# A change to a kernel

A Trainium2 kernel in raw Bass. Each change is traced through the code before it is run; then its result is given, and at the end why.

## The inputs

The reference program's inputs, by name, type and shape:

~~~text
x: float32 [32, 64, 1024]
itok_B_0_15: int32 [32]
L0_cond_weights: float32 [16, 64, 64]
L0_ffn_w_gate: float32 [8, 341, 128]
L0_ffn_w_up: float32 [8, 341, 128]
L0_ffn_w_down: float32 [8, 128, 341]
~~~

## The kernel

This version passes the check below. Parts that the changes do not touch are left out, as marked.

~~~python
import itertools
from contextlib import ExitStack
import concourse.bass as bass
from concourse import mybir
ALU = mybir.AluOpType
ACT = mybir.ActivationFunctionType
F32 = mybir.dt.float32
F16 = mybir.dt.float16
BF16 = mybir.dt.bfloat16
I32 = mybir.dt.int32
AX = mybir.AxisListType
P = 128
TOK = 256
SUB = TOK // P
TRIPLES = [(1, 2, 3), (1, 4, 5), (1, 7, 6), (2, 4, 6), (2, 5, 7), (3, 4, 7), (3, 6, 5)]
GAM = (1, -1, 1, 1)
TAU = (-1, 1, -1, -1)
G2 = (-1, 1)
T2 = (-1, 1)
def octonion_signs():
    s = {(0, 0): 1}
    for i in range(1, 8):
        s[0, i] = 1
        s[i, 0] = 1
        s[i, i] = -1
    for a, b, c in TRIPLES:
        for x, y in ((a, b), (b, c), (c, a)):
            s[x, y] = 1
            s[y, x] = -1
    return [[s[i ^ k, i] for i in range(8)] for k in range(8)]
RHO = (1, 1, 1, 1, 1, 1, 1, -1)
KAPPA = (1, 1, 1, -1, 1, 1, 1, 1)
F_SIGN = {(0, 0): (1, 1, -1, 1), (0, 1): (1, -1, -1, -1), (1, 0): (-1, 1, 1, -1), (1, 1): (1, 1, -1, -1)}
def parity(n):
    return -1 if bin(n).count("1") % 2 else 1
def weight(*terms):
    return tuple(sorted(terms))
def plan():
    e = octonion_signs()
    part, q, pr, r = {}, {}, {}, {}
    for K in range(4):
        for p in range(4):
            a, b, c, d = e[K][p], e[K][p + 4], e[K + 4][p], e[K + 4][p + 4]
            A = K ^ p
            B = A + 4
# ... lines 46 to 53 left out
    for a in range(2):
        for b in range(2):
            X, Y = part[2 * a, 2 * b], part[2 * a, 2 * b + 1]
            Z, W = part[2 * a + 1, 2 * b], part[2 * a + 1, 2 * b + 1]
# ... lines 58 to 65 left out
    for K in range(4):
        for h in range(2):
            total = {}
            def add(w, f, i):
                for j, s in w:
                    total[j, i] = total.get((j, i), 0) + s * f
            def add_s(w, f, p):
                add(w, f, p)
                add(w, f * TAU[p], p + 4)
# ... lines 75 to 100 left out
def build(nc, x, cond, cond_w, w_gate, w_up, w_down, out, count):
    NB, C, D = x.shape
    NQ = w_gate.shape[1]
    NT = NB * C // TOK
    BPT = TOK // C
    assert D == 8 * P and 2 * C == P and w_gate.shape == w_up.shape == w_down.shape == (P, NQ, 8, P)
    CHUNKS = [(K, w) for w in range(NQ) for K in range(4)]
    NC = len(CHUNKS)
    NU = NC // 2
    NR = 2 * NQ
    NOP = 14
    THIRD, LAST = NQ - 1, count // 8 // P - (NQ - 1) * P
    ROWS = (P, P, LAST)
    C3 = 4 * THIRD
    TOP_Y = float(2 ** 14)
    TOP_H = float(2 ** 14)
    SQRT_SHIFT = float(2 ** 64)
    Y_AFTER = {1: 0, 2: 1, 3: 2, 4: 3}
    NORM_AFTER = 5
    Y_AT_FIRST = {(1, 1): 0, (2, 1): 1, (3, 0): 2, (3, 1): 3}
    NORM_AT_FIRST = (4, 1)
    TERN_AFTER = {1: (1, 1), 3: (0, 2), 6: (1, 2)}
    TABLE_AFTER = {0: (0, 1), 2: (1, 1), 5: (0, 2), 6: (1, 2)}
    DOWN_AFTER = {0: 0, 4: 1, 7: 2}
    SCALES_AFTER_FIRST = 4
    Z_HI_AFTER = {5: 0, 7: 1}
    Z_LO_AFTER = {5: 0}
    Z_AFTER_FIRST = {8: 0, 9: 1, 10: 2, 11: 3}
    CORR_AFTER = range(2, NC)
    MIX_AT = [(c // 2, c % 2) for c in range(11, 23)]
    Y_PIECES = [slice(0, 4), slice(4, 8), slice(8, 14)]
    NY = len(Y_PIECES)
    wq, wpr, wr = plan()
    corr = down_plan()
    def both(j, a, b):
        return weight((j, a), (j + 4, b))
# ... lines 137 to 140 left out
    slots = {w: n for n, w in enumerate(order)}
    assert set(slots) == {w[0] for w in [*wr.values(), *wpr.values()]} | set(wq.values())
    NSLOT = len(slots)
    NBUILD = 8
    xr = x.rearrange("b c t -> (b c) t")
    outr = out.rearrange("b c t -> (b c) t")
    with ExitStack() as ctx:
        def sb(name, shape, dt):
            return ctx.enter_context(nc.sbuf_tensor(name, shape, dt))
        def sem(name):
            return ctx.enter_context(nc.semaphore(name))
# ... lines 152 to 156 left out
        y_f = sb("y_f", [P, NOP, TOK], F32)
        y_sq = sb("y_sq", [P, 8, TOK], BF16)
        h_op = sb("h_op", [P, NC, 2, 2, TOK], F16)
        z_op = sb("z_op", [P, NR, 2, 4, TOK], F16)
        h_f = sb("h_f", [P, NC, 2, TOK], F32)
        h_pairs = sb("h_pairs", [P, 2, 2, TOK], F32)
        z_f = sb("z_f", [P, 4, TOK], F32)
        x_in = sb("x_in", [P, SUB, D], F32)
        o_sb = sb("o_sb", [P, SUB, D], F32)
        cond_bd = sb("cond_bd", [P, SUB, P], F32)
        q_sb = sb("q_sb", [P, 2, TOK], F32)
        pu_sb = sb("pu_sb", [P, 2, 2, TOK], F32)
        p_sb, u_sb = pu_sb[:, 0], pu_sb[:, 1]
        odd_gu_sb = sb("odd_gu_sb", [P, 2 * SUB, 2, LAST], F32)
        ud_sb = sb("ud_sb", [P, SUB, 2, 2, P], F32)
# ... lines 172 to 179 left out
        ps = ctx.enter_context(nc.psum_tensor("ps", [P, 8, 512], F32))
        h_op_f32 = h_op[:].rearrange("p a b c t -> p (a b c t)").bitcast(F32)
        z_op_f16 = z_op[:].rearrange("p a b c t -> p (a b c t)")
        raw_n = 8 * P
        def of_window(ap, n):
            return ap[:, n * raw_n:(n + 1) * raw_n].rearrange("p (j o) -> p j o", j=8)
        raw = [[of_window(h_op_f32, 2 * w + m) for w in range(NQ)] for m in range(2)]
        tern = [[of_window(z_op_f16, 2 * w + m) for w in range(NQ)] for m in range(2)]
# ... lines 188 to 192 left out
        def col(n, w=1):
            return small[:, n:n + w]
# ... lines 195 to 198 left out
        minus_half = [col(13), col(14), col(15)]
        bound_scale, up_top, down_top, warm = col(16), col(17), col(18), col(19)
        def of_tile(T, n):
            return col(24 + 16 * (T % 2) + n)
        def y_norm2(T):
            return of_tile(T, 0)
        def y_pow(T):
            return of_tile(T, 1)
        def y_down(T):
            return of_tile(T, 2)
        def y_up(T):
            return of_tile(T, 3)
        def h_bound(T):
            return of_tile(T, 4)
        def h_pow(T):
            return of_tile(T, 5)
        def h_up(T):
            return of_tile(T, 6)
        def gate_scale(T):
            return of_tile(T, 7)
        def up_scale(T):
            return of_tile(T, 8)
        def down_scale(T):
            return of_tile(T, 9)
        Q_BANK, Y_BANK = 6, 7
        def bank_r(s, m):
            return ps[:, 3 * s + m, :].rearrange("p (h t) -> p h t", h=2)
        def bank_pr(s):
            return ps[:, 3 * s + 2, :].rearrange("p (m t) -> p m t", m=2)
        bank_q = ps[:, Q_BANK, :].rearrange("p (m t) -> p m t", m=2)
        def bank_y(T, r):
            n = [Y_BANK, 0, 1, 2][r] if T == 0 else Y_BANK
            return ps[:, n, :].rearrange("p (i t) -> p i t", i=2)
        W3 = 2 * LAST
        def bank_own3(c, s):
            return ps[:, 3 * (c % 2) + 1 + s, 0:2 * W3].rearrange("p (h r) -> p h r", h=2)
        def bank_pr3(c, s):
            return ps[:, 3 * (c % 2) + 1 + s, 2 * W3:3 * W3]
        bank_q3 = ps[:, Q_BANK, 0:SUB * W3].rearrange("p (s r) -> p s r", s=SUB)
        q3_sb = q_sb[:].rearrange("p m t -> p (m t)")[:, 0:SUB * W3].rearrange("p (s r) -> p s r", s=SUB)
        pu_flat = pu_sb[:].rearrange("p a m t -> p (a m t)")
        p3_sb = pu_flat[:, 0:SUB * W3].rearrange("p (s r) -> p s r", s=SUB)
        even_gu = pu_flat[:, SUB * W3:3 * SUB * W3].rearrange("p (a m r) -> p a m r", a=2 * SUB, m=2)
        def gu3(c):
            return odd_gu_sb[:] if c % 2 else even_gu
        def turned_bank(c):
            n = Y_BANK if c == NC - 2 else 3 * (c % 2)
            return ps[0:LAST, n, :].rearrange("p (h t) -> p h t", h=2)
        def h_bank(c):
            return turned_bank(c) if c >= C3 else bank_r(c % 2, 0)
        bank_norm = ps[:, Y_BANK, 0:TOK]
        def totals(m):
            return ps[:, Y_BANK, TOK:TOK + 1] if m == 2 else ps[:, 3 + m, 0:NQ]
        bank_mix = ps[:, Y_BANK, :].rearrange("p (r o) -> p r o", r=4)
        def down_banks(s):
            return {"c0": ps[:, 3 * s, :].rearrange("p (k o) -> p k o", k=4),
                    "c1": ps[:, 3 * s + 1, :].rearrange("p (k o) -> p k o", k=4),
                    "u0": ps[:, 3 * s + 2, :].rearrange("p (r h o) -> p r h o", r=2, h=2),
                    "u1": ps[:, Q_BANK + s, :].rearrange("p (r h o) -> p r h o", r=2, h=2)}
        gate_loaded = [sem(f"gate_loaded_{w}") for w in range(NQ)]
        up_loaded = [sem(f"up_loaded_{w}") for w in range(NQ)]
        down_loaded = sem("down_loaded")
        idx_loaded = sem("idx_loaded")
        cond_loaded = sem("cond_loaded")
        x_loaded = sem("x_loaded")
        residual_loaded = [sem(f"residual_loaded_{s}") for s in range(SUB)]
        out_stored = [sem(f"out_stored_{s}") for s in range(SUB)]
        ones_set = sem("ones_set")
        ident_set = sem("ident_set")
        cond_zeroed = sem("cond_zeroed")
        abs_summed = sem("abs_summed")
        abs_summed_dve = sem("abs_summed_dve")
        totals_ready = sem("totals_ready")
        total_ready = sem("total_ready")
        scale_ready = sem("scale_ready")
        fixed_scales = sem("fixed_scales")
        compared = sem("compared")
        tern_ready = [sem("gate_tern_ready"), sem("up_tern_ready"), sem("down_tern_ready")]
# ... lines 277 to 279 left out
        down_u_ready = sem("down_u_ready")
        y_done = sem("y_done")
        y_copied = sem("y_copied")
        y_squared = sem("y_squared")
        y_summed = sem("y_summed")
        norm_done = sem("norm_done")
        scales_set = sem("scales_set")
        y_hi_ready = sem("y_hi_ready")
        y_ready = sem("y_ready")
        q_done = sem("q_done")
        q_copied = sem("q_copied")
        pr_done = sem("pr_done")
        gate_done = sem("gate_done")
        up_done = sem("up_done")
        p_ready = sem("p_ready")
        g_ready = sem("g_ready")
        u_ready = sem("u_ready")
# ... lines 297 to 311 left out
        ud_ready = sem("ud_ready")
        wd_ready = sem("wd_ready")
        c_added = sem("c_added")
        w_added = sem("w_added")
        o_mixed = sem("o_mixed")
        o_ready = sem("o_ready")
        NS = 10
        z_dve = h_f[:, NC - 4:NC, 1, :]
        def last_rounds(T):
            ks = range(NR - 2, NR)
            return ks if T + 1 < NT else ks[::-1]
        def z_of(k):
            return (z_dve if k == NR - 1 else z_f)[0:ROWS[k // 2]]
# ... lines 325 to 348 left out
        MIXES = [(w, h, v) for w in range(NQ) for h, v in F_SIGN]
        assert len(MIXES) == len(MIX_AT)
        wd_last = ps[:, 0:2, :].rearrange("p k (r h o) -> p k r h o", r=2, h=2)
        def last_back(dve, r0):
            o = o_sb[:, 1, :].rearrange("p (h a b o) -> p h a b o", h=2, a=2, b=2)
            terms = wd_last[:, :, r0]
            even = o[:, :, :, 0, :]
            assert all(RHO[k] > 0 for k in (0, 1, 2, 3, 4, 5, 6)) and RHO[7] < 0
            dve.tensor_tensor(even, even, terms.rearrange("p k h o -> p h k o"), ALU.add)
            sign = parity(r0)
            for dst, src, f in ((o[:, 0, :, 1, :], terms[:, :, 0], sign), (o[:, 1, 0, 1, :], terms[:, 0, 1], sign),
                                (o[:, 1, 1, 1, :], terms[:, 1, 1], -sign)):
                last = dve.tensor_tensor(dst, dst, src, ALU.add if f > 0 else ALU.subtract)
            return last
        def back_to_outputs(eng, s, r0):
            o = o_sb[:, s, :].rearrange("p (h a b o) -> p h a b o", h=2, a=2, b=2)
            for h in range(2):
                for k0 in range(2):
                    signs = [RHO[4 * h + 2 * k1 + k0] * parity(k0 & r0) for k1 in range(2)]
                    k1_runs = [(slice(0, 2), signs[0])] if signs[0] == signs[1] else [
                        (slice(k1, k1 + 1), signs[k1]) for k1 in range(2)]
                    for k1, sign in k1_runs:
                        dst = o[:, h, k1, k0, :]
                        last = eng.tensor_tensor(dst, dst, wd_sb[:, s, k1, r0, h, :],
                                                 ALU.add if sign > 0 else ALU.subtract)
            return last
        def back(eng, T, s):
            n = SUB * T + s
            eng.wait_ge(c_added, n + 1)
            eng.wait_ge(wd_ready, n + 1)
            back_to_outputs(eng, s, 0).then_inc(w_added, 1)
            eng.wait_ge(w_added, n + 1)
            back_to_outputs(eng, s, 1).then_inc(o_ready, 1)
        def load_one_cond(eng, T, b):
            h = b % 2
            which = eng.value_load(idx_sb[0:1, T * BPT + b:T * BPT + b + 1], min_val=0, max_val=cond_w.shape[0] - 1)
            eng.dma_start(cond_bd[C * h:C * h + C, b // 2, C * h:C * h + C],
                          cond_w[bass.ds(which, 1), :, :].rearrange("a c d -> (a c) d")).then_inc(cond_loaded, 16)
        block = ctx.enter_context(nc.Block())
        @block.sync
        def _(sp):
            def load_x(T):
                if T > 0:
                    sp.wait_ge(y_done, 4 * T)
                sp.dma_start(x_in[:], xr[T * TOK:(T + 1) * TOK, :].rearrange("(s p) t -> p s t", p=P)
                             ).then_inc(x_loaded, 16)
            def load_cond(T):
                for b in range(BPT):
                    load_one_cond(sp, T, b)
            def rows(T, s):
                return slice(T * TOK + s * P, T * TOK + (s + 1) * P)
            def load_residual(T, s):
                if T > 0:
                    sp.wait_ge(out_stored[s], 16 * T)
                sp.dma_start(o_sb[:, s, :], xr[rows(T, s), :]).then_inc(residual_loaded[s], 16)
            def store(T, s):
                sp.wait_ge(o_ready, SUB * T + s + 1)
                sp.dma_start(outr[rows(T, s), :], o_sb[:, s, :]).then_inc(out_stored[s], 16)
            sp.dma_start(idx_sb[:], cond.rearrange("(a b) -> a b", a=1)).then_inc(idx_loaded, 16)
            load_x(0)
            sp.wait_ge(idx_loaded, 16)
            sp.wait_ge(cond_zeroed, 1)
            for b in range(BPT // 2):
                load_one_cond(sp, 0, b)
            for w in range(NQ):
                sp.dma_start(raw[1][w], w_up[:, w]).then_inc(up_loaded[w], 16)
            sp.dma_start(raw_down_at, w_down.rearrange("p w j o -> p (w j o)")).then_inc(down_loaded, 16)
            load_x(1)
            load_cond(1)
            sp.wait_ge(down_mixed, len(MIXES))
            sp.wait_ge(down_c_ready, NQ * len(corr))
            for s in range(SUB):
                load_residual(0, s)
            for T in range(NT):
                if T + 2 < NT:
                    load_x(T + 2)
                    load_cond(T + 2)
                if T + 1 < NT:
                    for s in range(SUB):
                        store(T, s)
                        load_residual(T + 1, s)
            store(NT - 1, 0)
            for h in range(2):
                cols = slice(h * D // 2, (h + 1) * D // 2)
                sp.wait_ge(c_added, SUB * NT + h)
                sp.dma_start(outr[rows(NT - 1, 1), cols], o_sb[:, 1, cols]).then_inc(out_stored[1], 16)
            for s in range(SUB):
                sp.wait_ge(out_stored[s], 16 * (NT + s))
        @block.gpsimd
        def _(pool):
            pool.memset(ones[:], 1.0).then_inc(ones_set, 1)
            pool.memset(cond_bd[:], 0.0).then_inc(cond_zeroed, 1)
            pool.memset(ones_bf[:], 1.0).then_inc(ones_set, 1)
            pool.memset(ident[:], 0.0).then_inc(ones_set, 1)
            pool.memset(minus_ident[:], 0.0).then_inc(ones_set, 1)
            pool.memset(ident_f32[:], 0.0).then_inc(ones_set, 1)
            pool.wait_ge(ones_set, 5)
            for dst, value in ((ident, 1.0), (minus_ident, -1.0), (ident_f32, 1.0)):
                pool.affine_select(out=dst[:], in_=dst[:], compare_op=ALU.not_equal, fill=value, base=0,
                                   pattern=[[-1, P]], channel_multiplier=1).then_inc(ident_set, 1)
            def signed_add(dst, a, b, sign):
                return pool.tensor_tensor(dst, a, b, ALU.add if sign > 0 else ALU.subtract)
            def sum_y(T):
                pool.wait_ge(y_copied, 4 * T + 4)
                if T > 0:
                    pool.wait_ge(y_ready, NY * T)
                for lo, hi in ((0, 1), (1, 2), (2, 4)):
                    signed_add(y_f[:, 8 + lo:8 + hi], y_f[:, lo:hi], y_f[:, 4 + lo:4 + hi], TAU[lo]
                               ).then_inc(y_summed, 1)
                pool.wait_ge(y_summed, 5 * T + 3)
                for b in range(2):
                    signed_add(y_f[:, 12 + b], y_f[:, 8 + 2 * b], y_f[:, 9 + 2 * b], T2[b]
                               ).then_inc(y_summed, 1)
            assert TAU[2] == TAU[3]
            def round_of_z(T, k):
                n = (NR - 1) * T + k
                pool.wait_ge(h_copied, NC * T + 4 * (k // 2) + 4)
                if n > 0:
                    pool.wait_ge(z_ready, n)
                pair_up(signed_add, k, h_pairs).then_inc(pairs_ready, 1)
                pool.wait_ge(pairs_ready, n + 1)
                if k > 0:
                    pool.wait_ge(z_lo_ready, NR * T + k)
                elif T > 0:
                    pool.wait_ge(z_lo_ready, NR * T)
                z, pairs = z_of(k), h_pairs[0:ROWS[k // 2]]
                signed_add(z[:, 0:2], pairs[:, 0], pairs[:, 1], 1)
                signed_add(z[:, 2:4], pairs[:, 0], pairs[:, 1], -1).then_inc(z_ready, 1)
            pool.wait_ge(slots_built[0], NBUILD)
            sum_y(0)
            for T in range(NT):
                if T > 0:
                    for s in range(SUB):
                        back(pool, T - 1, s)
                if T == 0:
                    pool.wait_ge(slots_built[1], NQ * NBUILD)
                    for k in range(4):
                        round_of_z(T, k)
                    sum_y(1)
                    round_of_z(T, 4)
                    continue
                round_of_z(T, 0)
                if T + 1 < NT:
                    sum_y(T + 1)
                for k in range(1, NR - 1):
                    round_of_z(T, k)
            back(pool, NT - 1, 0)
        @block.scalar
        def _(act):
            def copy_y(T, r):
                act.wait_ge(y_done, 4 * T + r + 1)
                if T > 0:
                    act.wait_ge(y_ready, NY * T)
                act.activation(y_f[:, 2 * r:2 * r + 2, :], bank_y(T, r), ACT.Copy).then_inc(y_copied, 1)
                if T > 0:
                    act.wait_ge(norm_done, T)
                act.activation(y_sq[:, 2 * r:2 * r + 2, :], bank_y(T, r), ACT.Square).then_inc(y_squared, 1)
            def y_hi(T):
                act.wait_ge(scales_set, NS * T + 5)
                if T > 0:
                    act.wait_ge(pr_done, NC * T)
                    act.wait_ge(up_done, NC * T)
                for i, ops in enumerate(Y_PIECES):
                    if i == NY - 1:
                        act.wait_ge(y_summed, 5 * T + 5)
                    act.activation(y_op[:, ops, 0, :], y_f[:, ops], ACT.Copy, scale=y_up(T)
                                   ).then_inc(y_hi_ready, 1)
            def split_h(T, c):
                n, s = NC * T + c, c % 2
                if c >= C3:
                    act.wait_ge(h_turned, 4 * T + c - C3 + 1)
                else:
                    act.wait_ge(h_ready, n + 1)
                if T > 0 and c == 0:
                    act.wait_ge(down_u_done, SUB * T)
                if T == 0 and c % 4 == 0:
                    act.wait_ge(tern_ready[0], c // 4 + 1)
                    act.wait_ge(tern_ready[1], c // 4 + 1)
                rows = slice(0, ROWS[c // 4])
                act.activation(h_op[rows, c, :, 0, :], h_bank(c), ACT.Copy).then_inc(h_hi_ready, 1)
                if T > 0 and c % 4 == 0:
                    act.wait_ge(pairs_ready, (NR - 1) * (T - 1) + min(2 * (c // 4) + 2, NR - 1))
                    if c == NC - 4:
                        act.wait_ge(z_lo_ready, NR * T)
                act.activation(h_f[rows, c], h_bank(c), ACT.Copy).then_inc(h_copied, 1)
            def z_hi(T, k):
                if k == NR - 1:
                    act.wait_ge(z_ready_dve, T + 1)
                else:
                    act.wait_ge(z_ready, (NR - 1) * T + k + 1)
                if T == 0 and k % 2 == 0:
                    for m in range(2):
                        act.wait_ge(slots_built[m], NBUILD * min(NQ, k + 2))
                    if k > 0:
                        act.wait_ge(tern_ready[2], NQ)
                act.activation(z_op[0:ROWS[k // 2], k, 0], z_of(k), ACT.Copy).then_inc(z_hi_ready, 1)
            def first_tile_at(c, half):
                if (c, half) in MIX_AT:
                    mix_out(MIX_AT.index((c, half)))
                if (c, half) in Y_AT_FIRST:
                    copy_y(1, Y_AT_FIRST[c, half])
            def chunk(T, c):
                n, u, s = NC * T + c, NU * T + c // 2, c % 2
                if s == 0:
                    act.wait_ge(q_done, u + 1)
                    if n > 0:
                        act.wait_ge(p_ready, n)
                    if c >= C3:
                        act.activation(q3_sb, bank_q3, ACT.Copy).then_inc(q_copied, 1)
                    else:
                        act.activation(q_sb[:], bank_q, ACT.Copy).then_inc(q_copied, 1)
                if 0 < c <= C3:
                    split_h(T, c - 1)
                if T == 0:
                    first_tile_at(c, 0)
                act.wait_ge(g_ready, n + 1)
                if c >= C3:
                    act.wait_ge(u_ready, n + 1)
                    gate = gu3(c)[:, :, 0]
                    act.activation(gate, gate, ACT.Silu, scale=gate_scale(T)).then_inc(silu_ready, 1)
                    if c > C3:
                        split_h(T, c - 1)
                    if T > 0 and c in (C3 + 1, NC - 1):
# ... lines 572 to 576 left out
            def copy_down(T, s):
                n = SUB * T + s
                act.wait_ge(down_u_done, n + 1)
                act.wait_ge(scales_set, NS * (T + 1))
                if T > 0:
                    act.wait_ge(wd_ready, n - 1)
                act.activation(ud_sb[:, s], down_banks(s)["u1"], ACT.Copy, scale=down_scale(T)).then_inc(ud_ready, 1)
            def mix_out(i):
                w, h, v = MIXES[i]
                act.wait_ge(down_mixed, i + 1)
                act.activation(down_u[:, w, v, :, h, :], bank_mix, ACT.Copy).then_inc(down_u_ready, 1)
            def sum_abs(n, src, size, dst):
                if n > 0:
                    act.wait_ge(abs_summed, n)
                act.activation(junk[:, 0:size], src, ACT.Abs, accum_out=dst).then_inc(abs_summed, 1)
            def sum_abs_of(m, w):
                act.wait_ge((gate_loaded, up_loaded)[m][w], 16)
                sum_abs(NQ * m + w, raw[m][w].rearrange("p j o -> p (j o)"), raw_n, abs_sum[m][:, w:w + 1])
# ... lines 595 to 635 left out
        def _(dve):
            def signed_add(dst, a, b, sign):
                return dve.tensor_tensor(dst, a, b, ALU.add if sign > 0 else ALU.subtract)
            def scales(m):
                dve.wait_ge(totals_ready, m + 1)
                src = totals(m)
                if m < 2:
                    dve.tensor_reduce(total[m], src, AX.X, ALU.add).then_inc(total_ready, 1)
                    dve.wait_ge(total_ready, m + 1)
                    src = total[m]
                for dst, f in ((scale[m], 1.0), (half[m], 0.5), (minus_half[m], -0.5)):
                    dve.tensor_scalar(dst, src, f / count, None, ALU.mult).then_inc(scale_ready, 1)
            def scales_of_ffn():
                dve.wait_ge(scale_ready, 6)
                dve.tensor_scalar(bound_scale, scale[0], scale[1], float(D), ALU.mult, ALU.mult).then_inc(
                    fixed_scales, 1)
                dve.tensor_scalar(up_top, scale[1], TOP_H, None, ALU.mult).then_inc(fixed_scales, 1)
            def scale_of_down():
                dve.wait_ge(scale_ready, 9)
                dve.tensor_scalar(down_top, scale[2], 0.25 / TOP_H, None, ALU.mult).then_inc(fixed_scales, 1)
            def ternary(m, w, dst, src, n):
                dve.wait_ge(scale_ready, 3 * (m + 1))
                dve.tensor_scalar(dst, src, minus_half[m], None, ALU.is_lt).then_inc(compared, 1)
                dve.wait_ge(compared, n + 1)
                dve.scalar_tensor_tensor(out=dst, in0=src, scalar=half[m], in1=dst, op0=ALU.is_gt,
                                         op1=ALU.subtract).then_inc(tern_ready[m], 1)
            def build_table(m, w):
                t, built = tern[m][w][:, :, 0:ROWS[w]], slots_built[m]
                def to(a, n):
                    return third_table[:, a:a + n, m, :] if w == THIRD else table[m][:, a:a + n, w, :]
                dve.wait_ge(tern_ready[m], w + 1)
                signed_add(to(0, 4), t[:, 0:4], t[:, 4:8], 1).then_inc(built, 1)
                signed_add(to(4, 4), t[:, 0:4], t[:, 4:8], -1).then_inc(built, 1)
                signed_add(to(14, 2), t[:, 4:7:2], t[:, 1:8:6], 1).then_inc(built, 1)
                signed_add(to(16, 2), t[:, 4:7:2], t[:, 1:8:6], -1).then_inc(built, 1)
                dve.tensor_scalar(to(18, 2), t[:, 4:8:3], 1.0, None, ALU.mult).then_inc(built, 1)
                dve.tensor_scalar(to(20, 1), t[:, 4:5], -1.0, None, ALU.mult).then_inc(built, 1)
# ... lines 673 to 675 left out
            def scales_of_tile(T):
                y_scales(T)
                h_scales(T)
                scale_down(T)
            def y_scales(T):
                n = NS * T
                dve.wait_ge(norm_done, T + 1)
                dve.tensor_reduce(y_norm2(T), bank_norm, AX.X, ALU.max).then_inc(scales_set, 1)
                dve.wait_ge(scales_set, n + 1)
# ... lines 685 to 705 left out
            def scale_down(T):
                dve.wait_ge(fixed_scales, 3)
                dve.tensor_scalar(down_scale(T), h_pow(T), down_top, None, ALU.mult).then_inc(scales_set, 1)
            def y_lo(T, pieces=range(NY)):
                dve.wait_ge(scales_set, NS * T + 5)
                for i in pieces:
                    ops = Y_PIECES[i]
                    dve.wait_ge(y_hi_ready, NY * T + i + 1)
                    dve.scalar_tensor_tensor(out=y_op[:, ops, 1, :], in0=y_f[:, ops], scalar=y_up(T),
                                             in1=y_op[:, ops, 0, :], op0=ALU.mult, op1=ALU.subtract
                                             ).then_inc(y_ready, 1)
            def h_lo(T, c):
                n, rows = NC * T + c, slice(0, ROWS[c // 4])
                dve.wait_ge(h_hi_ready, n + 1)
                dve.wait_ge(h_copied, n + 1)
                dve.tensor_tensor(h_op[rows, c, :, 1, :], h_bank(c), h_op[rows, c, :, 0, :], ALU.subtract
                                  ).then_inc(h_lo_ready, 1)
            def z_lo(T, k, i=None):
                dve.wait_ge(z_hi_ready, NR * T + (k if i is None else i) + 1)
                rows = slice(0, ROWS[k // 2])
                dve.tensor_tensor(z_op[rows, k, 1], z_of(k), z_op[rows, k, 0], ALU.subtract).then_inc(z_lo_ready, 1)
            def last_round_of_z(T):
                dve.wait_ge(h_copied, NC * (T + 1))
                dve.wait_ge(h_ready, NC * (T + 1))
                pair_up(signed_add, NR - 1, pu_sb).then_inc(pairs_ready_dve, 1)
                dve.wait_ge(pairs_ready_dve, T + 1)
                z, pairs = z_of(NR - 1), pu_sb[0:LAST]
                signed_add(z[:, 0:2], pairs[:, 0], pairs[:, 1], 1)
                signed_add(z[:, 2:4], pairs[:, 0], pairs[:, 1], -1).then_inc(z_ready_dve, 1)
            def add_p(dst, bank, m, K):
                pm = p_sb[:, m:m + 1, :]
                if GAM[K] > 0:
                    return dve.tensor_tensor(dst, bank, pm.broadcast_to([P, 2, TOK]), ALU.add)
                signed_add(dst[:, 0], bank[:, 0], p_sb[:, m], 1)
                return signed_add(dst[:, 1], bank[:, 1], p_sb[:, m], -1)
            def add_p3(c, s, K):
                dst, own, p = gu3(c), bank_own3(c, s), p3_sb[:, s]
                both = dst[:, 2 * s:2 * s + 2].rearrange("p h m r -> p h (m r)")
                if GAM[K] > 0:
                    return dve.tensor_tensor(both, own, p3_sb[:, s:s + 1].broadcast_to([P, 2, W3]), ALU.add)
                signed_add(both[:, 0], own[:, 0], p, 1)
                return signed_add(both[:, 1], own[:, 1], p, -1)
            def third_chunk(T, c):
                n, u, K = NC * T + c, NU * T + c // 2, CHUNKS[c][0]
                dve.wait_ge(q_copied, u + 1)
                dve.wait_ge(u_ready, n)
                if c == C3:
                    dve.wait_ge(h_ready, n)
                if c > C3 + 1:
                    dve.wait_ge(h_turned, 4 * T + c - C3 - 1)
                elif T > 0 and c == C3 + 1:
                    dve.wait_ge(h_turned, 4 * T)
                sign = G2[K // 2] if K % 2 else 1
                dve.wait_ge(gate_done, n + 1)
                signed_add(p3_sb[:, 0], bank_pr3(c, 0), q3_sb[:, 0], sign).then_inc(p3_ready, 1)
                dve.wait_ge(p3_ready, 4 * T + c - C3 + 1)
                add_p3(c, 0, K).then_inc(g_ready, 1)
                dve.wait_ge(up_done, n + 1)
                signed_add(p3_sb[:, 1], bank_pr3(c, 1), q3_sb[:, 1], sign).then_inc(p_ready, 1)
                dve.wait_ge(p_ready, n + 1)
                add_p3(c, 1, K).then_inc(u_ready, 1)
                if c > C3:
                    h_lo(T, c - 2)
                elif T > 0:
                    z_lo(T, 1)
                dve.wait_ge(u_ready, n + 1)
                dve.wait_ge(silu_ready, n + 1)
                gate, up = gu3(c)[:, :, 0], gu3(c)[:, :, 1]
                dve.scalar_tensor_tensor(out=gate, in0=up, scalar=up_scale(T), in1=gate, op0=ALU.mult, op1=ALU.mult
                                         ).then_inc(h_ready, 1)
            def chunk(T, c):
                if c >= C3:
                    third_chunk(T, c)
                    return
                n, u = NC * T + c, NU * T + c // 2
                K, s = CHUNKS[c][0], c % 2
                dve.wait_ge(q_copied, u + 1)
                dve.wait_ge(pr_done, n + 1)
                if n > 0:
                    dve.wait_ge(u_ready, n)
                if T > 0 and c == 0:
                    dve.wait_ge(z_ready_dve, T)
                signed_add(p_sb, bank_pr(s), q_sb[:], G2[K // 2] if K % 2 else 1).then_inc(p_ready, 1)
                if c > 0:
                    h_lo(T, c - 1)
                dve.wait_ge(p_ready, n + 1)
                dve.wait_ge(gate_done, n + 1)
                add_p(bank_r(s, 0), bank_r(s, 0), 0, K).then_inc(g_ready, 1)
                if 0 < T < NT - 1:
                    if c == NORM_AFTER + 1:
                        y_scales(T + 1)
                    if c == NORM_AFTER + 2:
                        h_scales(T + 1)
                        scale_down(T + 1)
                dve.wait_ge(up_done, n + 1)
                if n > 0:
                    dve.wait_ge(h_ready, n)
                add_p(u_sb[:], bank_r(s, 1), 1, K).then_inc(u_ready, 1)
                if c == 0:
                    dve.wait_ge(scales_set, NS * T + 9)
                dve.wait_ge(silu_ready, n + 1)
                dve.wait_ge(u_ready, n + 1)
                dve.scalar_tensor_tensor(out=bank_r(s, 0), in0=u_sb[:], scalar=up_scale(T), in1=bank_r(s, 0),
                                         op0=ALU.mult, op1=ALU.mult).then_inc(h_ready, 1)
            def add_down(T, s, halves=(0, 1)):
                n = SUB * T + s
                dve.wait_ge(scales_set, NS * (T + 1))
                dve.wait_ge(residual_loaded[s], 16 * (T + 1))
                dve.wait_ge(down_c_done, n + 1 + (halves[0] if T == NT - 1 else 0))
                o = o_sb[:, s, :].rearrange("p (h k o) -> p h k o", h=2, k=4)
                for h in halves:
                    last = dve.scalar_tensor_tensor(out=o[:, h], in0=down_banks(s)[f"c{h}"], scalar=down_scale(T),
                                                    in1=o[:, h], op0=ALU.mult, op1=ALU.add)
                last.then_inc(c_added, 1)
            def mix_down(T, s):
# ... lines 821 to 823 left out
                if T > 0:
                    dve.wait_ge(o_ready, n - 1)
                at_end = T == NT - 1 and s == 1
                if at_end:
                    dve.wait_ge(c_added, n)
                for k1 in range(2):
                    dst = wd_last[:, k1] if at_end else wd_sb[:, s, k1]
                    last = dve.scalar_tensor_tensor(out=dst, in0=down_banks(s)["u0"],
                                                    scalar=down_scale(T), in1=ud_sb[:, s], op0=ALU.mult,
                                                    op1=ALU.subtract if k1 else ALU.add)
                last.then_inc(wd_ready, 1)
            n_tern = itertools.count()
            def ternary_of(m, w):
                ternary(m, w, tern[m][w][:, :, 0:ROWS[w]], raw[m][w][:, :, 0:ROWS[w]], next(n_tern))
# ... lines 838 to 842 left out
            dve.tensor_reduce(abs_sum[1][:, NQ - 1:NQ], raw[1][NQ - 1].rearrange("p j o -> p (j o)"), AX.X, ALU.add,
                              apply_absolute_value=True).then_inc(abs_summed_dve, 1)
            scales(1)
            scales_of_ffn()
# ... lines 847 to 849 left out
            build_table(1, 0)
            y_lo(0, range(2, NY))
            ternary_of(0, 1)
            for T in range(NT):
                for c in range(NC):
# ... lines 855 to 859 left out
                    if T == 0:
# ... lines 861 to 864 left out
                        if c in DOWN_AFTER:
                            w = DOWN_AFTER[c]
                            ternary(2, w, tern_down[:, w], raw_down[w], next(n_tern))
                    if T == 0 and c == SCALES_AFTER_FIRST:
                        scales_of_tile(1)
                    z_after = Z_LO_AFTER if T > 0 else Z_AFTER_FIRST
                    if c in z_after:
                        z_lo(T, z_after[c])
                    if T > 0 and c == NC - 2:
                        z_lo(T, 2)
                h_lo(T, NC - 2)
# ... lines 876 to 879 left out
                for i, k in enumerate(last_rounds(T)):
                    z_lo(T, k, NR - 2 + i)
                if T + 1 < NT:
                    y_lo(T + 1)
                if T + 1 < NT:
                    for s in range(SUB):
                        add_down(T, s)
                    for s in range(SUB):
                        mix_down(T, s)
            T = NT - 1
            add_down(T, 0)
            mix_down(T, 0)
            mix_down(T, 1)
            dve.wait_ge(residual_loaded[1], 16 * NT)
            dve.wait_ge(wd_ready, SUB * NT)
            last_back(dve, 0).then_inc(o_mixed, 1)
            dve.wait_ge(o_mixed, 1)
# ... lines 897 to 901 left out
        def _(pe):
            def sum_abs(m):
                pe.wait_ge(abs_summed, (NQ, 2 * NQ - 1, 2 * NQ)[m])
                if m == 1:
                    pe.wait_ge(abs_summed_dve, 1)
                pe.matmul(totals(m), ones[:], abs_sum[m], start=True, stop=True).then_inc(totals_ready, 1)
            def mix(i):
                w, h, v = MIXES[i]
                pe.wait_ge(tern_ready[2], w + 1)
                if i == 0:
                    pe.wait_ge(ident_set, 2)
                    pe.wait_ge(scales_set, NS + 1)
                else:
                    pe.wait_ge(down_u_ready, i)
                for r in range(4):
                    for t, (j, sign) in enumerate(mixes[h, v, r]):
                        mm = pe.matmul(bank_mix[:, r, :], (ident if sign > 0 else minus_ident)[:], tern_down[:, w, j, :],
                                       start=(r == 0 and t == 0), stop=(t == 3), skip_group_check=True)
                mm.then_inc(down_mixed, 1)
            def y_round(T, r):
                if r == 0:
                    pe.wait_ge(x_loaded, 16 * (T + 1))
                    pe.wait_ge(cond_loaded, 16 * BPT * (T + 1))
                if T > 0:
                    pe.wait_ge(y_squared, 4 * T + r)
                    if r == 0:
                        pe.wait_ge(scales_set, NS * (T - 1) + 1)
                        if T > 1:
                            pe.wait_ge(ud_ready, SUB * (T - 1))
                            if T == 2:
                                pe.wait_ge(down_u_ready, len(MIXES))
                        else:
                            pe.wait_ge(scale_ready, 9)
                for i in range(2):
                    for s in range(SUB):
                        f = P * (2 * r + i)
                        mm = pe.matmul(bank_y(T, r)[:, i, P * s:P * s + P], x_in[:, s, f:f + P], cond_bd[:, s, :],
                                       start=True, stop=True)
                mm.then_inc(y_done, 1)
            def row_norms(T):
                pe.wait_ge(y_squared, 4 * T + 4)
                for i in range(8):
                    mm = pe.matmul(bank_norm, ones_bf[:], y_sq[:, i, :], start=(i == 0), stop=(i == 7))
                mm.then_inc(norm_done, 1)
            def group(dst, m, terms):
                for i, (slot, q, op) in enumerate(terms):
                    for e in range(2):
                        mm = pe.matmul(dst, table[m][:, slot, q, :], y_op[:, op, e, :],
                                       start=(i == 0 and e == 0), stop=(i == len(terms) - 1 and e == 1))
                return mm
            def group3(dst, s, terms):
                for i, (slot, op) in enumerate(terms):
                    for e in range(2):
                        mm = pe.matmul(dst, y_op[:, op, e, P * s:P * s + P],
                                       third_table[:, slot].rearrange("p m r -> p (m r)"),
                                       start=(i == 0 and e == 0), stop=(i == len(terms) - 1 and e == 1))
                return mm
            def third_chunk(T, c):
                n, u, K = NC * T + c, NU * T + c // 2, CHUNKS[c][0]
                if T == 0 and c == C3:
                    for m in range(2):
                        pe.wait_ge(slots_built[m], NBUILD * NQ)
                if c % 2 == 0:
                    pe.wait_ge(q_copied, u)
                    for s in range(SUB):
                        mm = group3(bank_q3[:, s], s, [(slots[wq[K // 2, b]], 12 + b) for b in range(2)])
                    mm.then_inc(q_done, 1)
                pe.wait_ge(u_ready, n - 1)
                pe.wait_ge(p_ready, n - 1)
                for s in range(SUB):
                    mm = group3(bank_pr3(c, s), s, [(slots[wpr[K, b][0]], 8 + wpr[K, b][1]) for b in range(2)])
                    if s:
                        mm.then_inc(pr_done, 1)
                    for h in range(2):
                        mm = group3(bank_own3(c, s)[:, h], s, [(slots[wr[h, K, p][0]], wr[h, K, p][1])
                                                               for p in range(4)])
                    mm.then_inc(up_done if s else gate_done, 1)
                    if T == 0 and s == 0:
                        first_tile_at(c, 0)
                if T == 0:
                    first_tile_at(c, 1)
                if c > C3:
                    turn(T, c - 1)
            def turn(T, c):
                n = NC * T + c
                if c == NC - 2:
                    if T == 0:
                        pe.wait_ge(ident_set, 3)
                        pe.wait_ge(down_u_ready, len(MIXES))
                    elif T + 1 < NT:
                        pe.wait_ge(scales_set, NS * (T + 1) + 1)
                    else:
                        pe.wait_ge(ud_ready, SUB * T)
                else:
                    pe.wait_ge(h_lo_ready, n - 1)
                    pe.wait_ge(h_copied, n - 1)
                pe.wait_ge(h_ready, n + 1)
                for h in range(2):
                    for s in range(SUB):
                        mm = pe.transpose(turned_bank(c)[:, h, P * s:P * s + P], gu3(c)[:, 2 * s + h, 0], ident_f32[:])
                mm.then_inc(h_turned, 1)
            def shared_pair(T, c):
                K, q = CHUNKS[c]
                u = NU * T + c // 2
                if u > 0:
                    pe.wait_ge(q_copied, u)
                if T > 0 and c == 0:
                    pe.wait_ge(ud_ready, SUB * (T - 1) + 1)
                for m in range(2):
                    mm = group(bank_q[:, m], m, [(slots[wq[K // 2, b]], q, 12 + b) for b in range(2)])
                mm.then_inc(q_done, 1)
            def shared(T, c):
                K, q = CHUNKS[c]
                n, s = NC * T + c, c % 2
                if n >= 2:
                    pe.wait_ge(p_ready, n - 1)
                if T > 0 and c < 2:
                    pe.wait_ge(wd_ready, SUB * (T - 1) + c + 1)
                for m in range(2):
                    mm = group(bank_pr(s)[:, m], m, [(slots[wpr[K, b][0]], q, 8 + wpr[K, b][1]) for b in range(2)])
                mm.then_inc(pr_done, 1)
            def own(T, c):
                K, q = CHUNKS[c]
                n, s = NC * T + c, c % 2
                if T > 0 and c < 2:
                    pe.wait_ge(c_added, SUB * (T - 1) + c + 1)
                for m in range(2):
                    if n >= 2:
                        if m == 0:
                            pe.wait_ge(h_lo_ready, n - 1)
                            pe.wait_ge(h_copied, n - 1)
                        else:
                            pe.wait_ge(u_ready, n - 1)
                    if T == 0 and c % 4 == 0:
                        pe.wait_ge(slots_built[m], NBUILD * (q + 1))
                    for h in range(2):
                        mm = group(bank_r(s, m)[:, h], m, [(slots[wr[h, K, p][0]], q, wr[h, K, p][1])
                                                           for p in range(4)])
                    mm.then_inc(up_done if m else gate_done, 1)
            def gate_up(T, c):
                if c >= C3:
                    third_chunk(T, c)
                    return
                if c == 0:
                    pe.wait_ge(y_ready, NY * T + 2)
                    own(T, c)
                    pe.wait_ge(y_ready, NY * T + 3)
                    shared_pair(T, c)
                    shared(T, c)
                    return
                if T == 0 and c % 4 == 0:
                    for m in range(2):
                        pe.wait_ge(slots_built[m], NBUILD * (c // 4 + 1))
# ... lines 1055 to 1062 left out
            def first_tile_at(c, half):
                if (c, half) in MIX_AT:
                    mix(MIX_AT.index((c, half)))
                if (c, half) in Y_AT_FIRST:
                    y_round(1, Y_AT_FIRST[c, half])
                if (c, half) == NORM_AT_FIRST:
                    row_norms(1)
            def down_c_of(w, halves=(0, 1)):
                for p in range(4):
                    for v in range(2):
                        for e in range(2):
                            for h in halves:
                                yield (f"c{h}", corr[h, v, p][0], h_op[0:ROWS[w], 4 * w + p, v, e],
                                       down_c[0:ROWS[w], w, v, p, h])
            def down_u_of(w):
                for v in range(2):
                    for e in range(2):
                        for r in range(4):
                            yield f"u{r // 2}", r % 2, z_op[0:ROWS[w], 2 * w + v, e, r], down_u[0:ROWS[w], w, v, r]
            def down_part(s, products, first, last, names=("c0", "c1", "u0", "u1")):
                banks = down_banks(s)
                products = list(products)
                begun = set() if first else set(names)
                ends = {bank: i for i, (bank, *_) in enumerate(products)}
                for i, (bank, place, operand, weights) in enumerate(products):
                    mm = pe.matmul(banks[bank][:, place], operand[:, P * s:P * s + P], weights,
                                   start=(bank not in begun), stop=(last and i == ends[bank]), skip_group_check=True)
                    begun.add(bank)
                return mm
            def down_banks_free(T, s):
                done = NC * (T + 1)
                turned = done if s else done - 3
                pe.wait_ge(h_lo_ready, turned)
                pe.wait_ge(h_copied, turned)
                pe.wait_ge(u_ready, done - 1 + s)
            def last_down(T):
# ... lines 1099 to 1108 left out
                for w in range(2):
                    down_part(1, down_u_of(w), w == 0, False, ("u0", "u1"))
                down_part(0, down_c_of(2), False, True).then_inc(down_c_done, 1)
                pe.wait_ge(z_lo_ready, n + NR)
                down_part(0, down_u_of(2), False, True).then_inc(down_u_done, 1)
                down_part(1, down_u_of(2), False, True).then_inc(down_u_done, 1)
                for h in range(2):
                    for w in range(NQ):
                        mm = down_part(1, down_c_of(w, (h,)), w == 0, w == NQ - 1, (f"c{h}",))
                    mm.then_inc(down_c_done, 1)
            def down(T):
                n = SUB * T
# ... lines 1121 to 1138 left out
                for s in range(SUB):
                    down_part(s, down_c_of(2), False, True).then_inc(down_c_done, 1)
                pe.wait_ge(z_lo_ready, NR * (T + 1))
                for s in range(SUB):
                    down_part(s, down_u_of(2), False, True).then_inc(down_u_done, 1)
            pe.wait_ge(ones_set, 4)
            for r in range(2):
# ... lines 1146 to 1167 left out
_INS = ["x", "itok_B_0_15", "L0_cond_weights", "L0_ffn_w_gate", "L0_ffn_w_up", "L0_ffn_w_down"]
def kernel(**inputs):
# ... lines 1170 to 1173 left out
    def in_windows(a, axis):
        n = a.shape[axis]
        pad = [(0, 0)] * 3
        pad[axis] = (0, -n % P)
        a = _np.pad(a, pad)
        return a.reshape(*a.shape[:axis], -1, P, *a.shape[axis + 1:])
# ... lines 1180 to 1186 left out
    for name in _INS:
        a = _np.ascontiguousarray(inputs[name])
        arrays[f"in_{name}_dram"] = a
        args.append(nc.dram_tensor(f"in_{name}_dram", a.shape, _mybir.dt.from_np(a.dtype), kind="ExternalInput").ap())
    args.append(nc.dram_tensor("out_dram", inputs["x"].shape, F32, kind="ExternalOutput").ap())
# ... lines 1192 to 1195 left out
~~~

## The check

Each version is built for the chip and then run in the instruction-level simulator with its race detector on. The run must end, and the outputs must be finite and agree with the reference within bounds. A version can fail by a data race, a semaphore race, a deadlock, NaN or inf, wrong values, a read of memory that it has not written, or a refusal by the build. The simulator fills memory that was never written with NaN and refuses most reads of bytes that still belong to an earlier tile.

## Change 1, to the kernel above

~~~diff
--- before.py
+++ after.py
@@ -223,8 +223,7 @@
         Q_BANK, Y_BANK = 6, 7
         def bank_r(s, m):
             return ps[:, 3 * s + m, :].rearrange("p (h t) -> p h t", h=2)
-        def bank_pr(s):
-            return ps[:, 3 * s + 2, :].rearrange("p (m t) -> p m t", m=2)
+        bank_pr = ps[:, 2, :].rearrange("p (m t) -> p m t", m=2)
         bank_q = ps[:, Q_BANK, :].rearrange("p (m t) -> p m t", m=2)
         def bank_y(T, r):
             n = [Y_BANK, 0, 1, 2][r] if T == 0 else Y_BANK
@@ -246,6 +245,10 @@
             return ps[0:LAST, n, :].rearrange("p (h t) -> p h t", h=2)
         def h_bank(c):
             return turned_bank(c) if c >= C3 else bank_r(c % 2, 0)
+        def bank_y_of(b):
+            return ps[:, (Y_BANK, 5)[b], 0:TOK].rearrange("p (i s t) -> p i s t", i=2, s=SUB)
+        def of_batch(ap, b):
+            return ap.rearrange("p i (s b t) -> p i s b t", s=SUB, b=2)[:, :, :, b]
         bank_norm = ps[:, Y_BANK, 0:TOK]
         def totals(m):
             return ps[:, Y_BANK, TOK:TOK + 1] if m == 2 else ps[:, 3 + m, 0:NQ]
@@ -497,12 +500,17 @@
         def _(act):
             def copy_y(T, r):
                 act.wait_ge(y_done, 4 * T + r + 1)
-                if T > 0:
-                    act.wait_ge(y_ready, NY * T)
-                act.activation(y_f[:, 2 * r:2 * r + 2, :], bank_y(T, r), ACT.Copy).then_inc(y_copied, 1)
-                if T > 0:
-                    act.wait_ge(norm_done, T)
-                act.activation(y_sq[:, 2 * r:2 * r + 2, :], bank_y(T, r), ACT.Square).then_inc(y_squared, 1)
+                parts = slice(2 * r, 2 * r + 2)
+                if T == 0:
+                    act.activation(y_f[:, parts, :], bank_y(T, r), ACT.Copy).then_inc(y_copied, 1)
+                    act.activation(y_sq[:, parts, :], bank_y(T, r), ACT.Square).then_inc(y_squared, 1)
+                    return
+                act.wait_ge(y_ready, NY * T)
+                act.activation(of_batch(y_f[:, parts], 0), bank_y_of(0), ACT.Copy)
+                act.activation(of_batch(y_f[:, parts], 1), bank_y_of(1), ACT.Copy).then_inc(y_copied, 1)
+                act.wait_ge(norm_done, T)
+                act.activation(of_batch(y_sq[:, parts], 0), bank_y_of(0), ACT.Square)
+                act.activation(of_batch(y_sq[:, parts], 1), bank_y_of(1), ACT.Square).then_inc(y_squared, 1)
             def y_hi(T):
                 act.wait_ge(scales_set, NS * T + 5)
                 if T > 0:
@@ -785,7 +793,7 @@
                     dve.wait_ge(u_ready, n)
                 if T > 0 and c == 0:
                     dve.wait_ge(z_ready_dve, T)
-                signed_add(p_sb, bank_pr(s), q_sb[:], G2[K // 2] if K % 2 else 1).then_inc(p_ready, 1)
+                signed_add(p_sb, bank_pr, q_sb[:], G2[K // 2] if K % 2 else 1).then_inc(p_ready, 1)
                 if c > 0:
                     h_lo(T, c - 1)
                 dve.wait_ge(p_ready, n + 1)
@@ -928,10 +936,21 @@
                         pe.wait_ge(scales_set, NS * (T - 1) + 1)
                         if T > 1:
                             pe.wait_ge(ud_ready, SUB * (T - 1))
+                            pe.wait_ge(wd_ready, SUB * (T - 1))
                             if T == 2:
                                 pe.wait_ge(down_u_ready, len(MIXES))
                         else:
                             pe.wait_ge(scale_ready, 9)
+                if T > 0:
+                    for i in range(2):
+                        f = P * (2 * r + i)
+                        for s in range(SUB):
+                            for b in range(2):
+                                rows = slice(C * b, C * b + C)
+                                mm = pe.matmul(bank_y_of(b)[:, i, s], x_in[rows, s, f:f + P], cond_bd[rows, s, rows],
+                                               start=True, stop=True)
+                    mm.then_inc(y_done, 1)
+                    return
                 for i in range(2):
                     for s in range(SUB):
                         f = P * (2 * r + i)
@@ -1013,12 +1032,12 @@
             def shared(T, c):
                 K, q = CHUNKS[c]
                 n, s = NC * T + c, c % 2
-                if n >= 2:
-                    pe.wait_ge(p_ready, n - 1)
-                if T > 0 and c < 2:
-                    pe.wait_ge(wd_ready, SUB * (T - 1) + c + 1)
+                if n > 0:
+                    pe.wait_ge(p_ready, n)
+                if T > 0 and c == 0:
+                    pe.wait_ge(wd_ready, SUB * (T - 1) + 1)
                 for m in range(2):
-                    mm = group(bank_pr(s)[:, m], m, [(slots[wpr[K, b][0]], q, 8 + wpr[K, b][1]) for b in range(2)])
+                    mm = group(bank_pr[:, m], m, [(slots[wpr[K, b][0]], q, 8 + wpr[K, b][1]) for b in range(2)])
                 mm.then_inc(pr_done, 1)
             def own(T, c):
                 K, q = CHUNKS[c]
~~~

### Trace

1. The hunks, in order.
- Hunk 1: `bank_pr(s)` (banks 2 and 5) becomes one `bank_pr` on bank 2.
- Hunk 2: new `bank_y_of(b)` on banks 7 and 5, columns 0:256, and new `of_batch`.
- Hunk 3: `copy_y` for T > 0 issues four activations from banks 7 and 5 into `y_f` and `y_sq`; increments of `y_copied` and `y_squared` sit on the second of each pair.
- Hunk 4: VectorE `chunk` reads `bank_pr` (bank 2) for every c < C3.
- Hunk 5: `y_round` gains `wd_ready >= SUB*(T-1)` for T > 1, r = 0, and eight K = 64 matmuls for T > 0.
- Hunk 6: `shared` waits on `p_ready >= n`, and on `wd_ready` only at c = 0; it writes bank 2.

2. Constants. `ROWS` has three entries, so NQ = 3, NC = 12, C3 = 8. C = 64, SUB = 2, BPT = 4, TOK = 256.

3. Shapes and values. `bank_y_of(b)` is [P, 2, 2, 64], since 256 / (2·2) = 64. `of_batch(y_f[:, parts], b)` splits 256 into s = 2, b = 2, t = 64 and gives [P, 2, 2, 64]. They match. The matmul has lhsT `x_in[rows, s, f:f + P]` [64, 128] and rhs `cond_bd[rows, s, rows]` [64, 64], both starting at partition 0 or 64; the output is [128, 64]. The old column 128·s + 64·b + t contracted over 128 rows, where `cond_bd` is zero outside block b. The new product equals it and lands at the same `y_f` column. `load_one_cond` writes exactly the block read, and `cond_loaded` is still waited on.

4. Two row tiles. The Trainium skill, "PSUM — Partial Sum Buffer", states that different row tiles may not write one bank at the same time. Rows 0:64 go to bank 7 and rows 64:128 to bank 5, so the pair is apart. Could an earlier full-array matmul still be writing bank 5 or 7? The Trainium skill, "TensorE: Matmul & The Clock Gate", states that matmuls start and end in program order; the products of `shared_pair`, `shared` and `own` in chunks 1 to 4 write banks 0 to 4 and 6. Each matmul has `start=True, stop=True`, which clears bits only, and nothing accumulates afterwards in the round.

5. Round to round. `pe.wait_ge(y_squared, 4 * T + r)`: for T = 1, r = 1 the value is 5, raised by the last Square of `copy_y(1, 0)`, which reads bank 5. The bank 7 Copy and Square carry no increment; they precede it on ScalarE, whose queue the PSUM page calls strict FIFO. `y_done` rides on the last matmul, in order by step 4. Counts per round stay at one each, so `sum_y`, `row_norms` and `load_x` keep their values.

6. Bank 2 between chunks. For c > 0, `shared(T, c)` waits `p_ready >= n`, raised by the `signed_add(p_sb, bank_pr, ...)` of chunk n−1, the only reader. For T = 0, c = 1: `p_ready >= 1` needs `q_copied >= 1` and `pr_done >= 1`, both from chunk 0. For c = 2: `p_ready >= 2` needs `q_copied >= 1`, `pr_done >= 2`, `u_ready >= 1`, all from earlier TensorE work. The order inside `gate_up` for c > 0 is left out; the printed waits depend only on earlier chunks, so no cycle shows.

7. Bank 2 at c = 8. `third_chunk` uses banks 1 and 2 for even c. It waits `u_ready >= n - 1` and `p_ready >= n - 1`, which is chunk 6. Chunk 7's `bank_pr` used to be bank 5 and is now bank 2. TensorE writes, for s = 1, `bank_pr3(8, 1)` and `bank_own3(8, 1)` in bank 3·0 + 1 + 1 = 2. Is VectorE's chunk 7 read of bank 2 ordered before those writes?

8. The waits before that write, for T = 0, n = 8, u = 4:
- `slots_built[m] >= 24`: raised by `build_table`, whose call places are partly left out; `TABLE_AFTER` puts the last build after chunk 6, before chunk 7's read on VectorE.
- `q_copied >= 4`: the ScalarE copy in chunk 6, after `q_done >= 4` and `p_ready >= 6`. That is chunk 5's read.
- `u_ready >= 7`, `p_ready >= 7`: chunk 6's instructions. Chunk 7's read raises `p_ready` to 8.
- Between s = 0 and s = 1, `first_tile_at(8, 0)`: `MIX_AT` holds (5,1), (6,0), (6,1), (7,0), (7,1), (8,0), so `mix(5)` runs. It waits `tern_ready[2] >= 2` (`MIXES[5]` has w = 1, made after chunk 4) and `down_u_ready >= 5`, from `mix_out(4)` at (7,1) on ScalarE.

9. Does `mix_out(4)` follow chunk 7's read? ScalarE `chunk(0, 7)` has `act.wait_ge(g_ready, n + 1)` = 8 after `first_tile_at(c, 0)`. The half 1 call is in the left-out lines after that wait. `g_ready` = 8 comes from `add_p`, behind `dve.wait_ge(p_ready, n + 1)` = 8. So for T = 0 a chain can close the hazard.

10. T = 1, c = 8: n = 20, u = 10. No `first_tile_at` and no `slots_built` wait. `q_copied >= 10` is the copy at c = 6 (u = 9), behind `p_ready >= 18`. `u_ready >= 19` and `p_ready >= 19` are chunk c = 6 (n = 18). The read at c = 7 raises `p_ready` to 20, and no printed wait reaches it. What of TensorE's chunk 7? `shared` waits `p_ready >= 19`; `own` waits `h_lo_ready`, `h_copied`, `u_ready >= 18`, all from c = 5. A `y_round` or `row_norms` call sits after c ≤ 5 by `Y_AFTER` and `NORM_AFTER`. `turn` is not called at c = C3 and comes later otherwise. The read of bank 2 columns 0:512 and the `group3` writes into columns 0:3·W3 are therefore unordered. In time the read often comes first, since s = 0 runs before; the missing order holds on every schedule. `load_x(1)` is unconditional, so NT ≥ 2 and T = 1 exists.

11. Bank 2 across tiles. `down_banks(0)["u0"]` is bank 2, read by `mix_down(T-1, 0)`; `wd_ready >= SUB*(T-1) + 1` at c = 0 covers it. The dropped c = 1 wait guarded bank 5, which `shared` no longer writes.

12. Bank 5. `down_banks(1)["u0"]` of tile T−2 is read by `mix_down(T-2, 1)`; the added wait, 2 for T = 2, covers it. `totals(m)` uses banks 3, 4, 7. `third_chunk(T, 9)` writes bank 5 for s = 1 after `u_ready >= n - 1` (c = 7), which follows `silu_ready` of c = 7, later on ScalarE than the `copy_y` calls placed by `Y_AFTER` and `Y_AT_FIRST` at c ≤ 4. Those call places are partly left out. `h_bank` readers of bank 7 from the prior tile precede `ud_ready` as before.

13. Weighing. Operands, values, counts and bank 5 close on printed lines. One fault remains: `third_chunk` keeps `pe.wait_ge(p_ready, n - 1)` while chunk 7's partial product moved into bank 2, which c = 8 overwrites. T = 0 is probably covered through `mix(5)`; T = 1 has no covering wait. The forecast is a data race on PSUM bank 2 between VectorE's `signed_add(p_sb, bank_pr, ...)` at c = 7 and TensorE's `group3` at c = 8, s = 1.

Verdict before the run: it fails with a data race (chance of passing: 9 in 100).

### Result

The version failed with a data race.

~~~text
PsumBankConflict: PSUM bank conflict (core 0): PE WRITE(ps) and the earlier DVE READ(ps) both use PSUM bank 2, partitions 0-31, and nothing orders them: the earlier instruction is DVE instruction #240 and engine PE is only synchronized with DVE instructions through #238.
Prior Instruction I-3044 : DVE TensorTensor wait:S[u_ready]>=19 out=[dt.float32@pu_sb_set:[[1024, 128], [1, 512]]] in=[dt.float32@ps_set+1024:[[4096, 128], [1, 512]], dt.float32@q_sb_set:[[512, 128], [1, 512]]] op=AluOpType.add  update:S[p_ready]++1
Current Instruction I-6477 :  PE Matmult out=[dt.float32@ps_set+1364:[[4096, 128], [1, 170]]] in=[dt.float16@third_table_set+2720:[[3570, 128], [1, 170]], dt.float16@y_op_set+4736:[[7168, 128], [1, 128]]] start_tensor_calc=True stop_tensor_calc=False tile_size=(128, 128) tile_position=(0, 0) 
~~~

## Trying a fix

Steps 7 and 10 found it: the DVE read waiting `u_ready` >= 19 is chunk 7 of tile 1. PE's write starts at `ps` 1364 = 1024 + 2*170, `bank_pr3(8, 1)`; `p_ready >= 19` stops one short of that read. At C3, PE needs 20.

~~~diff
--- before.py
+++ after.py
@@ -987,5 +987,5 @@
                     mm.then_inc(q_done, 1)
                 pe.wait_ge(u_ready, n - 1)
-                pe.wait_ge(p_ready, n - 1)
+                pe.wait_ge(p_ready, n if c == C3 else n - 1)
                 for s in range(SUB):
                     mm = group3(bank_pr3(c, s), s, [(slots[wpr[K, b][0]], 8 + wpr[K, b][1]) for b in range(2)])
~~~

At n = 20 the wait for 20 orders chunk 7's read before every bank 2 write of chunk 8. That read needs only earlier TensorE work and the q copy of chunk 6, so no cycle arises, and no count changes. For c = 9, bank 5 has no chunk 7 reader; `row_norms` already waits for the `copy_y` reads. The main risk is a hidden conflict on bank 5 around the down banks, whose code is partly left out. Chance of passing: 90 in 100.

The patched version passed the check.

The run confirms that, with the wait for 20 at c = 8, the check finds no fault; the patched version was not run on a chip. The forecast's "needs only earlier TensorE work and the q copy of chunk 6" is false: the read also waits for `u_ready` >= 19, which VectorE raises in chunk 6 without chunk 8, so still no cycle arises. This cures the fault; given up is overlap of the s = 0 products in bank 1 with that read. That `row_norms` covers bank 5 at T > 0 rests on left-out call places.

## Why change 1 failed

The deciding rule is the check's: two engines on one PSUM bank need an ordering. The Trainium skill, "PSUM — Partial Sum Buffer", states the same per bank × quadrant, and says that an overlap raises `PSUM_COLLISION` and gives readers wrong data. A chip would be harmed whenever the two accesses overlap in time, or when the write lands before the read (not run). Before the change c = 7 read bank 5, and bank 2's last reader, c = 6, was covered by `pe.wait_ge(p_ready, n - 1)`.

The trace in hindsight. Steps 7 and 10 decided it, and the patched version passed with the one wait moved. Step 12 is false where it says that `u_ready` of c = 7 follows `silu_ready` of c = 7: VectorE's `chunk` raises `u_ready` before `dve.wait_ge(silu_ready, n + 1)`, and of the `silu_ready` increments it follows only those up to c = 6, through `dve.wait_ge(h_ready, n)`. A direct order for bank 5 is `pe.wait_ge(y_squared, 4 * T + 4)` in `row_norms`, whose call places at T > 0 are left out. Step 13 is false where it says that bank 5 closes on printed lines, since step 12 needs left-out call places. Step 9 placed ScalarE's half 1 call in left-out lines by a guess; the report arriving at T = 1 fits a covered T = 0. Steps 4, 6, 8, 10 and 12 rested on left-out call places. The pass agrees with bank 5 being ordered but does not show by which chain.

To carry over. When a double-buffered PSUM bank is collapsed to one, list every writer of the surviving bank, including unchanged functions that reuse it, and check that each `n - 1` wait still reaches the increment of the bank's last reader. Run the check for a tile that lacks the first tile's extra waits.
